# A change to a kernel

A Trainium2 kernel in raw Bass. Each change is traced through the code before it is run; then its result is given, and at the end why.

## The inputs

From the reference program:

~~~python
kernel_name = 'mk_gnn_resnorm_d2_gnn_r32_8f750e'
~~~

The reference program's inputs, by name, type and shape:

~~~text
x: float32 [3125, 64]
src: int32 [103125]
dst: int32 [103125]
L0_gnn_Wl: float32 [3, 64, 64]
L0_gnn_Wr: float32 [3, 64, 64]
L0_gnn_b: float32 [3, 64]
L1_gnn_Wi: float32 [128, 64]
L1_gnn_bi: float32 [128]
L1_gnn_Wq: float32 [4, 128, 128]
L1_gnn_bq: float32 [4, 128]
L1_gnn_Wk: float32 [4, 128, 128]
L1_gnn_bk: float32 [4, 128]
L1_gnn_Wv: float32 [4, 128, 128]
L1_gnn_bv: float32 [4, 128]
L1_gnn_Ws: float32 [4, 128, 128]
L1_gnn_bs: float32 [4, 128]
L1_gnn_Wbeta: float32 [4, 1, 384]
L1_gnn_ln_g: float32 [4, 128]
L1_gnn_ln_b: float32 [4, 128]
L1_gnn_W1: float32 [4, 512, 128]
L1_gnn_b1: float32 [4, 512]
L1_gnn_W2: float32 [4, 128, 512]
L1_gnn_b2: float32 [4, 128]
L1_gnn_Wo: float32 [64, 128]
L1_gnn_bo: float32 [64]
~~~

## The kernel

This version passes the check below. Parts that the changes do not touch are left out, as marked.

~~~python
from contextlib import ExitStack
import concourse.bass as bass
from concourse import mybir
ALU = mybir.AluOpType
ACT = mybir.ActivationFunctionType
AX = mybir.AxisListType
F32 = mybir.dt.float32
BF16 = mybir.dt.bfloat16
I32 = mybir.dt.int32
P = 128
DEBUG = False
def build(nc, t_in, out, dbg=None):
    N, D = t_in["x"].shape
    E = t_in["src"].shape[0]
    HID = t_in["wqkvs"].shape[1]
    LS, LT = t_in["wlr"].shape[0], t_in["wqkvs"].shape[0]
    FF = t_in["w1t"].shape[2]
    HEADS = 8
    DH = HID // HEADS
    VW = DH + 1
    KV = HID + HEADS * VW
    FC = FF // P
    T = -(-N // P)
    NP = T * P
    LAST = N - (T - 1) * P
    DUMMY = NP
    CH = 8
    CH_LOG = 3
    NB = 4
# ... lines 30 to 35 left out
    ZW = 512
    Z_STORES = 16 * (3 + -(-((E + CH) // ZW) // P))
    G = next(g for g in (5, 4, 3, 2, 1) if T % g == 0)
    SS = 64
    SC = SS // CH
    LO = 32
    HI = NP // LO
# ... lines 43 to 46 left out
    with ctx:
        def sb(name, shape, dt=F32):
            return ctx.enter_context(nc.sbuf_tensor(name, shape, dt))
# ... lines 50 to 53 left out
        def dram(name, shape, dt=F32):
            return nc.dram_tensor(name, shape, dt, kind="Internal").ap()
# ... lines 56 to 63 left out
        ident = sb("ident", [P, P])
# ... lines 65 to 81 left out
        pool_a = sb("pool_a", [P, NB * CH * KV])
# ... lines 83 to 91 left out
        s_next = pool_a[0:64, 6 * P:6 * P + 64]
        s_before = pool_a[:, 7 * P:8 * P]
        s_col = pool_a[:, 8 * P:8 * P + 8]
        s_place = pool_a[:, 8 * P + 8:8 * P + 9].bitcast(I32)
        s_src = pool_a[:, 8 * P + 9:8 * P + 10].bitcast(I32)
        disorder = sb("disorder", [P, 2])
        hot_hi = [pool_a[:, JB * 32 * u:JB * 32 * (u + 1)].bitcast(BF16).rearrange("p (j c) -> p j c", c=64) for u in range(2)]
        hot_lo = [pool_a[:, JB * 32 * (2 + u):JB * 32 * (3 + u)].bitcast(BF16).rearrange("p (j c) -> p j c", c=64) for u in range(2)]
        keys_bc = pool_a[:, 0:NP]
        greater = pool_a[:, NP:2 * NP]
        deg_nat = sb("deg_nat", [64, 64])
# ... lines 103 to 109 stand in the diff
        rec = sb("rec", [P, T, 4], I32)
        run_at = sb("run_at", [P, 1])
        run_i = sb("run_i", [P, NB, 1], I32)
        raw = sb("raw", [P, NB, CH], I32)
# ... lines 114 to 118 left out
        xs = pool_a[:, 0:NB * CH * D].rearrange("p (u s d) -> p u s d", u=NB, s=CH)
        kv = pool_a[:, :].rearrange("p (u s d) -> p u s d", u=NB, s=CH)
        xp = pool_b[:, 0:T * D].rearrange("p (t d) -> p t d", d=D)
        kvn = pool_b[:, :].rearrange("p (t d) -> p t d", d=KV)
        x0 = sb("x0", [P, T, D])
        agg = sb("agg", [P, D])
        part = sb("part", [P, D])
        cat = sb("cat", [P, P])
        catT = sb("catT", [P, P])
        wlr = sb("wlr", [P, LS, D])
# ... lines 129 to 146 stand in the diff
        arena = sb("arena", [P, 3, T, HID])
        h_all = arena[:, 0, :, :]
        q_all = arena[:, 1, :, :]
        r_all = arena[:, 2, :, :]
        y_all = sb("y_all", [P, T, D])
        q_t = sb("q_t", [P, HID])
        prod = sb("prod", [P, CH, HID])
# ... lines 154 to 158 left out
        wv = sb("wv", [P, 2, CH + 1, HEADS * VW])
        acc = sb("acc", [P, G, HEADS * VW])
        rden = sb("rden", [P, G, HEADS])
        tri = sb("tri", [P, G, 3, HID])
        gate = sb("gate", [P, 4, G])
        y = sb("y", [P, G, HID])
        stats = sb("stats", [P, T, 6])
        mv = sb("mv", [P, T, 2])
        std = sb("std", [P, T])
        rstd = sb("rstd", [P, T])
        h1 = sb("h1", [P, G, HID])
        hs = sb("hs", [P, G, HID])
        turned_work = sb("turned_work", [P, 2 * G * P + 2 * FC * P])
# ... lines 172 to 178 stand in the diff
            return base[:, at:at + n // 2].bitcast(BF16)
        cw = P * LO // 2
        in_a = 3 * T * HID // cw
        where = [(free_a, i * cw) for i in range(in_a)] + [(pool_a, 5 * LO * D // 2 + i * cw) for i in range(NC - in_a)]
        cnt = [half(space, at, P * LO)[0:HI, :].rearrange("a (d b) -> a d b", b=LO) for space, at in where[:NC]]
        xnat = pool_a[0:HI, 0:LO * D].rearrange("a (b f) -> a b f", b=LO)
        x3 = half(pool_a, LO * D, LO * 3 * D)[0:HI, :].rearrange("a (b c f) -> a b c f", b=LO, c=3)
        slot_f = pool_a[:, 0:T * SS].rearrange("p (t s) -> p t s", s=SS)
        slot_v = pool_a[:, T * SS:2 * T * SS].rearrange("p (t s) -> p t s", s=SS)
        raw64 = pool_a[:, 2 * T * SS:3 * T * SS].bitcast(I32).rearrange("p (t s) -> p t s", s=SS)
        slot_i = pool_a[:, 3 * T * SS:4 * T * SS].bitcast(I32).rearrange("p (t s) -> p t s", s=SS)
# ... lines 190 to 206 left out
        p_turn = psum[0:2]
        p_wide = psum[2:4]
        p_f2 = psum[4:6]
        p_acc = psum[6]
        p_t2 = psum[7]
        names = """const_pool const_dve dst_free dst_ld src_ld zero_st hot_ready hot_used hist_done
# ... lines 213 to 215 left out
            out_ready out_st past_wait ones_ready b1_done b1_used w1_ld kv_ready kv_st d_ready e_done z_ready z_done var_ready std_done h1_ready h1_turned h1T_ready f1_done g_done f2_done hs_ready hs_turned hT_ready proj_done x1_ready x1_turned xT_ready hi_done hi_ready gelu_done fvar_ready fstd_done h_saved w_ready sum_done acc_saved o_done
# ... lines 217 to 219 left out
        S = {n: sem(n) for n in names}
# ... lines 221 to 226 left out
        def base(eng, t):
            return eng.value_load(meta[0:1, bass.ds(t, 1)], min_val=0, max_val=GMAX)
        def disordered(eng):
            return eng.value_load(meta[0:1, 30:31], min_val=0, max_val=E)
        def chunk_total(eng):
            return eng.value_load(meta[0:1, T:T + 1], min_val=NB, max_val=GMAX)
# ... lines 233 to 238 stand in the diff
            sp.dma_start(src_run[0:E].rearrange("(a b) -> a b", a=625),
                         t_in["src"].rearrange("(a b) -> a b", a=625)).then_inc(S["src_ld"], 16)
            sp.dma_start(xtab[0:N, :], t_in["x"]).then_inc(S["src_ld"], 16)
            sp.wait_ge(S["dst_free"], 1)
            sp.dma_start(dst_i[0:P - 1, :], t_in["dst"][0:(P - 1) * EJ].rearrange("(p j) -> p j", j=EJ)).then_inc(S["dst_ld"], 16)
            sp.dma_start(dst_i[P - 1:P, 0:EL], t_in["dst"][(P - 1) * EJ:E].rearrange("(p j) -> p j", p=1)).then_inc(S["dst_ld"], 16)
            sp.dma_start(dnext[0:P - 1, :], t_in["dst"][1:(P - 1) * EJ + 1].rearrange("(p j) -> p j", j=EJ)).then_inc(S["next_ld"], 16)
            sp.dma_start(dnext[P - 1:P, 0:EL - 1], t_in["dst"][(P - 1) * EJ + 1:E].rearrange("(p j) -> p j", p=1)).then_inc(S["next_ld"], 16)
            sp.dma_start(src_i[0:P - 1, :], t_in["src"][0:(P - 1) * EJ].rearrange("(p j) -> p j", j=EJ)).then_inc(S["src_i_ld"], 16)
            sp.dma_start(src_i[P - 1:P, 0:EL], t_in["src"][(P - 1) * EJ:E].rearrange("(p j) -> p j", p=1)).then_inc(S["src_i_ld"], 16)
# ... lines 249 to 251 left out
            rows = n_tail // ZW
            for r in range(0, rows, P):
                m = min(P, rows - r)
                sp.dma_start(src_run[E + r * ZW:E + (r + m) * ZW].rearrange("(p j) -> p j", j=ZW), zi[0:m, :]).then_inc(S["zero_st"], 16)
# ... lines 256 to 275 stand in the diff
            sp.wait_ge(S["nat_st"], 48)
            sp.dma_start(keys_bc, natural[0:1, 0:NP].partition_broadcast(P)).then_inc(S["nat_ldb"], 16)
            for i in range(3):
                sp.dma_start(nat_row[:, i, :], natural[i, 0:NP].rearrange("(t p) -> t p", p=P)).then_inc(S["nat_ld"], 16)
# ... lines 280 to 283 left out
            def feed(sems, layers, before=None):
                ids_ld, rows_ld, chunk_done, gathered = sems
                sp.sem_inc(chunk_done, NB)
                with sp.Fori(0, layers) as layer:
                    if before:
                        before(layer)
                    with sp.Fori(0, total, NB) as g:
                        q = layer * total + g
                        k = q // NB
                        for u in range(NB):
                            wait_count(sp, chunk_done, q + (u + 1))
                            sp.dma_start(ids[:, u, :], slot_ids[bass.ds(g + u, 1), :, :].rearrange("a p s -> (a p) s")).then_inc(ids_ld[u], 16)
                            if u >= 2:
                                wait_count(sp, rows_ld[u - 2], 16 * CH * k + 16 * CH)
                                sp.sem_inc(gathered, 1)
                            else:
                                with sp.If(g > 0):
                                    wait_count(sp, rows_ld[u + NB - 2], 16 * CH * k)
                                    sp.sem_inc(gathered, 1)
                    kl = (layer + 1) * total // NB
                    for u in range(NB - 2, NB):
                        wait_count(sp, rows_ld[u], 16 * CH * kl)
                        sp.sem_inc(gathered, 1)
            def lists_by_chunk():
                with sp.Fori(0, total, NB) as g:
                    k = g // NB
                    for u in range(NB):
                        wait_count(sp, raw_ld[u], 16 * k + 16)
                        sp.sem_inc(S["raw_in"], 1)
# ... lines 313 to 316 left out
                    sp.sem_inc(S["ids_stored"], NB)
# ... lines 318 to 331 left out
            def counts_in():
                with sp.Fori(0, LS) as layer:
# ... lines 334 to 336 left out
                    sp.dma_start(xnat.rearrange("a b f -> a (b f)"), xtab[0:NP, :].rearrange("(a b) f -> a (b f)", b=LO)).then_inc(S["xnat_ld"], 16)
# ... lines 338 to 344 left out
            with sp.If(base(sp, 1) > SC):
                lists_by_chunk()
                feed(SG, LS)
            with sp.Else():
                lists_and_counts()
# ... lines 350 to 356 stand in the diff
        @block.gpsimd
        def _(pool):
            nc.gpsimd.iota(diff_i[:, :], pattern=[[1, P]], base=0, channel_multiplier=-1).then_inc(S["const_pool"], 1)
            nc.gpsimd.iota(iota64_i[:, :], pattern=[[1, P]], base=0, channel_multiplier=0).then_inc(S["const_pool"], 1)
# ... lines 361 to 381 left out
            def gather(sems, layer, table, rows):
# ... lines 383 to 393 left out
            def store(table, rows, ready, stored, count):
                for t in range(T):
                    wait_count(pool, ready, count * T + (t + 1))
                    pool.indirect_dma_start(table, bass.IndirectOffsetOnAxis(ap=posn[:, t, 0:1], axis=0),
                                            rows[:, t, :], None).then_inc(stored, 16)
                wait_count(pool, stored, count * (16 * T) + 16 * T)
# ... lines 400 to 419 left out
            store(kvtab, kvn, S["kv_ready"], S["kv_st"], 0)
            with pool.Fori(0, LT - 1) as layer:
                gather(TR, layer, kvtab, kv)
                all_read(TR, layer)
# ... lines 424 to 430 stand in the diff
        @block.vector
        def _(dve):
            nc.vector.memset(dst_i, -1)
# ... lines 434 to 439 stand in the diff
            nc.vector.tensor_scalar(ident[:, :], diff_i[:, :], 0.0, None, ALU.is_equal)
            nc.vector.tensor_scalar(upper[:, :], diff_i[:, :], 0.0, None, ALU.is_gt)
            nc.vector.tensor_copy(iota64[:, :], iota64_i[:, :])
            nc.vector.tensor_copy(iota8[:, :], iota64_i[:, 0:CH])
# ... lines 444 to 449 left out
            nc.vector.tensor_reduce(disorder[:, 0:1], dhi, AX.X, ALU.add)
# ... lines 451 to 470 left out
            nc.vector.tensor_reduce(rowsum[:, 0:1], p_hist[0:64, 0:64], AX.X, ALU.add).then_inc(S["pre_ready"], 1)
# ... lines 472 to 480 left out
            nc.vector.tensor_tensor(off_nat[:, :], off_nat[:, :], deg_nat[:, :], ALU.subtract).then_inc(S["nat_ready"], 1)
# ... lines 482 to 520 left out
            def mask_by_chunk():
                with dve.Fori(0, T) as t:
                    dve.drain()
                    nc.vector.tensor_copy(left[:, :], deg_pos[:, bass.ds(t, 1)])
                    with dve.Fori(base(dve, t), base(dve, t + 1)) as g:
# ... lines 526 to 535 left out
                        nc.vector.tensor_scalar(ids_out[:, bass.ds(u, 1), :], rawf[:, :], float(DUMMY), None, ALU.add).then_inc(S["ids_ready"], 1)
# ... lines 537 to 542 left out
            def sage_by_gather():
                with dve.Fori(0, LS) as layer:
                    with dve.Fori(0, T) as t:
                        dve.drain()
                        nc.vector.memset(agg[:, :], 0.0)
                        with dve.Fori(base(dve, t), base(dve, t + 1)) as g:
                            wait_count(dve, SG[3], layer * total + g + 1)
                            dve.drain()
                            nc.vector.tensor_reduce(part[:, :], xs[:, bass.ds(g % NB, 1), :, :].rearrange("p u s d -> p d (u s)"),
                                                    AX.X, ALU.add).then_inc(SG[2], 1)
# ... lines 553 to 677 left out
            for t in range(T):
                nc.vector.tensor_scalar(x0[:, t, :], x0[:, t, :], mv[:, t, 0:1], rstd[:, t:t + 1], ALU.subtract, ALU.mult)
            dve.drain()
            nc.vector.memset(kvn[:, :, :], 1.0)
            nc.vector.memset(ones_row[:, :], 1.0)
            dve.drain().then_inc(S["ones_ready"], 1)
            dve.wait_ge(S["b1_done"], 1)
            nc.vector.tensor_copy(b1_all[:, :], p_t2[:, 0:LT * FC])
            dve.drain().then_inc(S["b1_used"], 1)
            with dve.Fori(0, T // G) as j:
                nc.vector.tensor_copy(y[:, :, 0:D], x0[:, bass.ds(j * G, G), :])
# ... lines 689 to 697 stand in the diff
                u = g % NB
                wait_count(dve, TR[3], ql + 1)
                dve.drain()
                nc.vector.tensor_tensor(prod[:, :, :], kv[:, bass.ds(u, 1), :, 0:HID].rearrange("p u s d -> p (u s) d"),
                                        q_t[:, :].unsqueeze(1).to_broadcast((P, CH, HID)), ALU.mult)
                nc.vector.tensor_scalar(empty[:, :], ids[:, bass.ds(u, 1), :], float(DUMMY), NEG, ALU.is_equal, ALU.mult)
                dve.drain()
                nc.vector.tensor_reduce(score[:, :, 0:CH].rearrange("p h s -> p s h"),
                                        prod[:, :, :].rearrange("p s (h d) -> p s h d", d=DH), AX.X, ALU.add)
# ... lines 707 to 712 left out
                nc.vector.tensor_tensor(delta[:, bass.ds(g % 2, 1), :, :].rearrange("p a h s -> p (a h) s"), score[:, :, :],
                                        top[:, :].unsqueeze(2).to_broadcast((P, HEADS, CH + 1)), ALU.subtract).then_inc(S["d_ready"], 1)
                dve.drain()
                nc.vector.tensor_copy(score[:, :, CH], top[:, :])
            def weigh(g, ql):
                u, v = g % NB, g % 2
                wait_count(dve, S["e_done"], ql + 1)
                nc.vector.tensor_tensor(wv[:, bass.ds(v, 1), 0:CH, :].rearrange("p a s (h w) -> p (a s) h w", w=VW),
                                        kv[:, bass.ds(u, 1), :, HID:KV].rearrange("p u s (h w) -> p (u s) h w", w=VW),
                                        expo[:, bass.ds(v, 1), :, 0:CH].rearrange("p a h s -> p (a s) h").unsqueeze(3).to_broadcast((P, CH, HEADS, VW)),
                                        ALU.mult).then_inc(TR[2], 1)
                wait_count(dve, S["sum_done"], ql + 1)
                nc.vector.tensor_tensor(wv[:, bass.ds(v, 1), CH, :].rearrange("p a (h w) -> p (a h) w", w=VW),
# ... lines 726 to 744 stand in the diff
                accw = acc[:, :, :].rearrange("p i (h w) -> p i h w", w=VW)
                nc.vector.tensor_scalar(rden[:, :, :], accw[:, :, :, DH], 1e-16, None, ALU.add)
                nc.vector.tensor_copy(tri[:, :, 1, :], r_all[:, ts, :])
                dve.drain()
                nc.vector.reciprocal(rden[:, :, :], rden[:, :, :])
                dve.drain()
                for i in range(G):
                    nc.vector.tensor_tensor(tri[:, i, 0, :].rearrange("p (h w) -> p h w", w=DH), accw[:, i, :, 0:DH],
                                            rden[:, i, :].unsqueeze(2).to_broadcast((P, HEADS, DH)), ALU.mult)
                dve.drain()
                nc.vector.tensor_tensor(tri[:, :, 2, :], tri[:, :, 0, :], tri[:, :, 1, :], ALU.subtract)
# ... lines 756 to 774 left out
                for i in range(G):
                    nc.vector.bn_aggr(mv[:, i, :], stats[:, i, :])
                dve.drain()
                nc.vector.tensor_scalar(std[:, 0:G], mv[:, 0:G, 1], 1e-5, None, ALU.add)
                dve.drain().then_inc(S["var_ready"], 1)
                wait_count(dve, S["std_done"], m + 2)
                nc.vector.reciprocal(rstd[:, 0:G], std[:, 0:G])
                dve.drain()
                for i in range(G):
                    nc.vector.tensor_scalar(y[:, i, :], y[:, i, :], mv[:, i, 0:1], rstd[:, i:i + 1], ALU.subtract, ALU.mult)
                dve.drain()
                nc.vector.tensor_tensor(y[:, :, :], y[:, :, :], lng_bc[:, bass.ds(layer, 1), :].to_broadcast((P, G, HID)), ALU.mult)
# ... lines 787 to 828 stand in the diff
            def run_starts():
                act.sem_inc(S["ids_stored"], NB)
                with act.Fori(0, T) as t:
                    act.drain()
                    nc.scalar.activation(run_at[:, :], off_pos[:, bass.ds(t, 1)], ACT.Copy)
                    with act.Fori(base(act, t), base(act, t + 1)) as g:
                        wait_count(act, S["ids_stored"], g + 1)
                        act.drain()
                        nc.scalar.activation(run_i[:, bass.ds(g % NB, 1), :], run_at[:, :], ACT.Copy).then_inc(S["run_ready"], 1)
                        nc.scalar.activation(run_at[:, :], run_at[:, :], ACT.Copy, bias=float(CH))
            def counts_out():
                for k in range(PAIRS):
                    act.wait_ge(S["halves_turned"], k + 1)
                    nc.scalar.copy(halvesT[:, k, :, :].rearrange("p c d -> p (c d)"), psum[k % 2][:, 0:2 * P]).then_inc(S["halvesT_ready"], 1)
                act.sem_inc(S["cq_ready"], 2)
# ... lines 844 to 854 left out
            def turned_cats():
                with act.Fori(0, LS * T) as n:
                    wait_count(act, S["catt"], n + 1)
                    nc.scalar.copy(catT[:, :], p_t[:, 0:P]).then_inc(S["catc"], 1)
            with act.If(base(act, 1) > SC):
                run_starts()
                turned_cats()
            with act.Else():
                counts_out()
                turned_cats()
# ... lines 865 to 894 stand in the diff
                act.drain()
                nc.scalar.copy(b1[:, :], b1_all[:, bass.ds(layer * FC, FC)])
                with act.Fori(0, T // G) as j:
                    m = layer * (T // G) + j
                    for i in range(G):
                        t = j * G + i
                        with act.Fori(base(act, t), base(act, t + 1)) as g:
                            wait_count(act, S["d_ready"], layer * total + g + 1)
                            v = bass.ds(g % 2, 1)
                            nc.scalar.activation(expo[:, v, :, :].rearrange("p a h s -> p (a h s)"),
                                                 delta[:, v, :, :].rearrange("p a h s -> p (a h s)"), ACT.Exp)
# ... lines 906 to 932 stand in the diff
            zb = zeros[:, 0:32].bitcast(BF16)
            pe.sem_inc(S["hot_used"], 2)
            nc.tensor.matmul(p_hist[0:64, 0:64], zb, zb, start=True, stop=False)
            with pe.Fori(0, EJ // (2 * JB)) as i:
                for u in range(2):
                    wait_count(pe, S["hot_ready"], 2 * i + (u + 1))
                    for j in range(JB):
                        mm = nc.tensor.matmul(p_hist[0:64, 0:64], hot_hi[u][:, j, :], hot_lo[u][:, j, :], start=False, stop=False)
                    mm.then_inc(S["hot_used"], 1)
# ... lines 942 to 945 left out
            for i in range(3):
                nc.tensor.transpose(p_t[:, i * T:(i + 1) * T], nat_row[:, i, :], ident[0:T, 0:T]).then_inc(S["nat_turned"], 1)
            pe.wait_ge(S["deg_ready"], 1)
            nc.tensor.transpose(p_t[0:T, 0:P], deg_pos[:, :], ident[:, :]).then_inc(S["degT_done"], 1)
# ... lines 950 to 953 left out
            pe.wait_ge(S["w_ld"], W_LOADS)
            def product(layer, n):
                wait_count(pe, S["catp"], n + 1)
                nc.tensor.transpose(p_t[:, 0:P], cat[:, :], ident[:, :]).then_inc(S["catt"], 1)
                wait_count(pe, S["catc"], n + 1)
                nc.tensor.matmul(p_y[:, 0:D], catT[:, :], wlr[:, bass.ds(layer, 1), :], start=True, stop=True).then_inc(S["mm_done"], 1)
            def count_edges():
# ... lines 961 to 967 left out
                pe.sem_inc(S["hot2_used"], 2)
                with pe.Fori(0, PAIRS) as k:
                    for v in range(4):
                        wait_count(pe, S["hot2_ready"], 4 * k + (v + 1))
                        wait_count(pe, S["cq_ready"], 4 * k + (v + 1))
                        for d in range(Q):
                            for c in range(2):
                                rows = slice(SS * c, SS * c + SS)
                                mm = nc.tensor.matmul(psum[4 * (v % 2) + 2 * c + d // 16][0:HI, d % 16 * LO:(d % 16 + 1) * LO],
                                                      hots[v % 2][0][rows, d, :], hots[v % 2][1][rows, d, :], start=True, stop=True)
                        mm.then_inc(S["hot2_used"], 1)
            def aggregate():
                pe.sem_inc(S["big_done"], NC)
                with pe.Fori(0, LS) as layer:
                    wait_count(pe, S["x3_ready"], layer + 1)
                    with pe.Fori(0, T // G) as j:
                        for i in range(G):
                            n = layer * T + j * G + i
                            wait_count(pe, cnt_ld[i], (layer * (T // G) + j) * 16 + 16)
                            for b in range(LO):
                                mm = nc.tensor.matmul(p_big[i % 2][:, 0:3 * D], cnt[i][:, :, b], x3[:, b, :, :].rearrange("a c f -> a (c f)"),
                                                      start=(b == 0), stop=(b == LO - 1))
                            mm.then_inc(S["big_done"], 1)
# ... lines 991 to 994 left out
            with pe.If(disordered(pe) > 0):
                with pe.Fori(0, EJ) as j:
                    wait_count(pe, S["s_hot"], j + 1)
                    nc.tensor.transpose(psum[1][0:64, 0:P], s_a[:, 0:64], ident[:, :])
                    nc.tensor.transpose(psum[1][0:64, P:2 * P], s_b[:, 0:64], ident[:, :]).then_inc(S["s_turned"], 1)
# ... lines 1000 to 1004 left out
            with pe.If(base(pe, 1) > SC):
# ... lines 1006 to 1008 left out
            with pe.Else():
                count_edges()
                aggregate()
# ... lines 1012 to 1053 stand in the diff
                            for s in range(CH + 1):
# ... lines 1055 to 1079 stand in the diff
    from concourse import mybir as mb
    from concourse.bass_utils import run_bass_kernel_spmd as run
    a = {k: np.asarray(v) for k, v in inputs.items()}
    turned = lambda w: np.swapaxes(w, -1, -2)
    given = {
        "x": a["x"], "src": a["src"], "dst": a["dst"],
        "wlr": np.concatenate([a["L0_gnn_Wl"], a["L0_gnn_Wr"]], axis=1),
        "bl": a["L0_gnn_b"],
        "wi": a["L1_gnn_Wi"].T, "bi": a["L1_gnn_bi"][None],
        "wqkvs": np.concatenate([turned(a["L1_gnn_W" + c]) for c in "qkvs"], axis=2),
# ... lines 1090 to 1097 left out
    arrays, t_in = {}, {}
    for name, v in given.items():
        v = np.ascontiguousarray(v)
        arrays["in_" + name] = v
        t_in[name] = nc.dram_tensor("in_" + name, v.shape, mb.dt.from_np(v.dtype), kind="ExternalInput").ap()
# ... lines 1103 to 1107 left out
~~~

## The check

Each version is built for the chip and then run in the instruction-level simulator with its race detector on. The run must end, and the outputs must be finite and agree with the reference within bounds. A version can fail by a data race, a semaphore race, a deadlock, NaN or inf, wrong values, a read of memory that it has not written, or a refusal by the build. The simulator fills memory that was never written with NaN and refuses most reads of bytes that still belong to an earlier tile.

## Change 1, to the kernel above

~~~diff
--- before.py
+++ after.py
@@ -103,7 +103,7 @@
         off_nat = sb("off_nat", [64, 64])
         key_nat = sb("key_nat", [64, 64])
         rowsum = sb("rowsum", [64, 2])
-        nat_row = sb("nat_row", [T, 3, P])
+        nat_row = pool_a[0:T, 2 * NP:2 * NP + 3 * P].rearrange("t (c p) -> t c p", c=3)
         nat_col = sb("nat_col", [P, 3, T])
         rank_f = sb("rank_f", [P, T])
         rank_i = sb("rank_i", [P, T], I32)
@@ -129,18 +129,16 @@
         bl_bc = sb("bl_bc", [P, LS, D])
         floors = sb("floors", [P, LS])
         wi = sb("wi", [D, HID])
-        wqkvs = sb("wqkvs", [P, LT, 4 * HID])
+        wqkvs = sb("wqkvs", [P, LT + 1, 4 * HID])
         w1 = sb("w1", [P, FF])
         w2 = sb("w2", [P, LT, FC, HID])
-        wo = sb("wo", [P, D])
         bi_bc = sb("bi_bc", [P, HID])
         ones_row = sb("ones_row", [1, P])
-        bqkvs_row = sb("bqkvs_row", [1, LT, 4 * HID])
+        bqkvs_row = sb("bqkvs_row", [1, LT + 1, 4 * HID])
         b2_row = sb("b2_row", [1, LT, HID])
         wbeta_bc = sb("wbeta_bc", [P, LT, 3 * HID])
         lng_bc = sb("lng_bc", [P, LT, HID])
         lnb_bc = sb("lnb_bc", [P, LT, HID])
-        bo_bc = sb("bo_bc", [P, D])
         b1_row = sb("b1_row", [LT * FC, P])
         b1_all = sb("b1_all", [P, LT * FC])
         b1 = sb("b1", [P, FC])
@@ -172,7 +170,7 @@
         h1T = turned_work[:, 0:G * P]
         hT = turned_work[:, G * P:2 * G * P]
         gT = turned_work[:, 2 * G * P:].rearrange("p (u c k) -> p u c k", u=2, c=FC)
-        triw = turned_work[:, 0:G * 3 * HID].rearrange("p (i f) -> p i f", i=G)
+        triw = wv[:, :, :, :].rearrange("p a s f -> p (a s f)")[:, 0:G * 3 * HID].rearrange("p (i f) -> p i f", i=G)
         NC = G
         free_a = arena[:, :, :, :].rearrange("p a t d -> p (a t d)")
         def half(base, at, n):
@@ -233,6 +231,8 @@
         def wait_count(eng, semaphore, count):
             eng.wait_ge(semaphore, count)
             eng.sem_inc(S["past_wait"], 1)
+        def column(i):
+            return p_f2[i % 2][:, i // 2 * P:(i // 2 + 1) * P]
         block = ctx.enter_context(nc.Block())
         @block.sync
         def _(sp):
@@ -256,20 +256,20 @@
             sp.dma_start(src_run[E + rows * ZW:2 * E + CH].rearrange("(p j) -> p j", p=1), zi[0:1, 0:n_tail - rows * ZW]).then_inc(S["zero_st"], 16)
             sp.dma_start(xtab[N:NP + 1, :], zeros[0:NP + 1 - N, 0:D]).then_inc(S["zero_st"], 16)
             sp.dma_start(kvtab[DUMMY:DUMMY + 1, :], zeros[0:1, 0:KV]).then_inc(S["zero_st"], 16)
-            for tile, name in ((wlr, "wlr"), (wqkvs, "wqkvs")):
-                sp.dma_start(tile[:, :, :], t_in[name].rearrange("l k n -> k l n")).then_inc(S["w_ld"], 16)
+            sp.dma_start(wlr[:, :, :], t_in["wlr"].rearrange("l k n -> k l n")).then_inc(S["w_ld"], 16)
+            sp.dma_start(wqkvs[:, 0:LT, :], t_in["wqkvs"].rearrange("l k n -> k l n")).then_inc(S["w_ld"], 16)
+            sp.dma_start(wqkvs[:, LT, 0:D], t_in["wo"]).then_inc(S["w_ld"], 16)
             for layer in range(LT):
                 sp.dma_start(w2[:, layer, :, :], t_in["w2t"][layer].rearrange("(c k) n -> k c n", k=P)).then_inc(S["w_ld"], 16)
-            for tile, name in ((wi, "wi"), (wo, "wo")):
-                sp.dma_start(tile[:, :], t_in[name]).then_inc(S["w_ld"], 16)
+            sp.dma_start(wi[:, :], t_in["wi"]).then_inc(S["w_ld"], 16)
             sp.dma_start(b1_row[:, :], t_in["b1"].rearrange("l (c k) -> (l c) k", k=P)).then_inc(S["w_ld"], 16)
             for tile, name in ((bl_bc, "bl"), (wbeta_bc, "wbeta"), (lng_bc, "lng"), (lnb_bc, "lnb")):
                 flat = t_in[name].rearrange("(a l) n -> a (l n)", a=1)
                 sp.dma_start(tile[:, :, :].rearrange("p l n -> p (l n)"), flat.partition_broadcast(P)).then_inc(S["w_ld"], 16)
-            for tile, name in ((bqkvs_row, "bqkvs"), (b2_row, "b2")):
-                sp.dma_start(tile[:, :, :], t_in[name].rearrange("(a l) n -> a l n", a=1)).then_inc(S["w_ld"], 16)
-            for tile, name in ((bi_bc, "bi"), (bo_bc, "bo")):
-                sp.dma_start(tile[:, :], t_in[name].partition_broadcast(P)).then_inc(S["w_ld"], 16)
+            for tile, name in ((bqkvs_row[:, 0:LT, :], "bqkvs"), (b2_row[:, :, :], "b2")):
+                sp.dma_start(tile, t_in[name].rearrange("(a l) n -> a l n", a=1)).then_inc(S["w_ld"], 16)
+            sp.dma_start(bqkvs_row[:, LT, 0:D], t_in["bo"]).then_inc(S["w_ld"], 16)
+            sp.dma_start(bi_bc[:, :], t_in["bi"].partition_broadcast(P)).then_inc(S["w_ld"], 16)
             sp.wait_ge(S["nat_ready"], 1)
             for i, t in enumerate((key_nat, off_nat, deg_nat)):
                 sp.dma_start(natural[i, :].rearrange("(a b) -> a b", b=64), t[:, :]).then_inc(S["nat_st"], 16)
@@ -350,7 +350,7 @@
                 counts_in()
             sp.sem_inc(S["f1_done"], 1)
             def load_w1(layer):
-                wait_count(sp, S["f1_done"], layer * T + 1)
+                wait_count(sp, S["f1_done"], layer * T + G + 1)
                 sp.dma_start(w1[:, :], t_in["w1t"][bass.ds(layer, 1), :, :].rearrange("a k n -> (a k) n")).then_inc(S["w1_ld"], 16)
             feed(TR, LT, load_w1)
             sp.wait_ge(S["out_st"], 16 * T)
@@ -424,7 +424,7 @@
                 store(kvtab, kvn, S["kv_ready"], S["kv_st"], layer + 1)
             gather(TR, LT - 1, kvtab, kv)
             for t in range(T):
-                pool.wait_ge(S["out_ready"], t // G + 1)
+                pool.wait_ge(S["out_ready"], t + 1)
                 m = P if t < T - 1 else LAST
                 pool.indirect_dma_start(out, bass.IndirectOffsetOnAxis(ap=posn[0:m, t, 0:1], axis=0),
                                         y_all[0:m, t, :], None).then_inc(S["out_st"], 16)
@@ -434,6 +434,8 @@
             nc.vector.memset(src_i, 0)
             nc.vector.memset(dnext, 1 << 20).then_inc(S["dst_free"], 1)
             nc.vector.memset(zeros[:, :], 0.0).then_inc(S["const_dve"], 1)
+            nc.vector.memset(wqkvs[:, LT, D:4 * HID], 0.0)
+            nc.vector.memset(bqkvs_row[:, LT, D:4 * HID], 0.0)
             nc.vector.memset(floors[:, 0:LS - 1], 0.0)
             nc.vector.memset(floors[:, LS - 1:LS], -3.0e38)
             dve.wait_ge(S["const_pool"], 4)
@@ -689,9 +691,9 @@
                 dve.drain().then_inc(S["x1_ready"], 1)
                 wait_count(dve, S["hi_done"], j * G + G)
                 for i in range(G):
-                    nc.vector.tensor_tensor(h1[:, i, :], p_f2[i // 4][:, i % 4 * P:(i % 4 + 1) * P], bi_bc[:, :], ALU.add)
+                    nc.vector.tensor_tensor(h1[:, i, :], column(i), bi_bc[:, :], ALU.add)
                 dve.drain().then_inc(S["hi_ready"], 1)
-                wait_count(dve, S["hs_ready"], j + 1)
+                wait_count(dve, S["hs_ready"], j * G + G)
                 nc.vector.tensor_copy(h_all[:, bass.ds(j * G, G), :], hs[:, :, :])
                 dve.drain().then_inc(S["h_saved"], 1)
             def scores(g, ql, layer):
@@ -726,19 +728,33 @@
                                         p_acc[:, 0:HEADS * VW].rearrange("p (h w) -> p h w", w=VW),
                                         expo[:, bass.ds(v, 1), :, CH:CH + 1].rearrange("p a h s -> p (a h) s").to_broadcast((P, HEADS, VW)),
                                         ALU.mult).then_inc(S["w_ready"], 1)
-            def attend(j, layer):
+            def attend(j, layer, m):
                 first = base(dve, j * G)
-                with dve.Fori(j * G, j * G + G) as t:
+                for i in range(G):
+                    t = j * G + i
                     dve.drain()
                     nc.vector.tensor_copy(q_t[:, :], q_all[:, bass.ds(t, 1), :])
                     nc.vector.memset(score[:, :, CH], 2 * NEG)
                     with dve.Fori(base(dve, t), base(dve, t + 1)) as g:
                         ql = layer * total + g
                         scores(g, ql, layer)
-                        with dve.If(g > first):
+                        if i:
                             weigh(g + (2 * NB - 1), ql - 1)
+                        else:
+                            with dve.If(g > first):
+                                weigh(g + (2 * NB - 1), ql - 1)
+                    if i:
+                        with dve.If(j > 0):
+                            new_state((j * G + (i - 1 - G)).with_bounds(min_val=0, max_val=T - 1), i - 1, m)
                 last = base(dve, j * G + G)
                 weigh(last + (2 * NB - 1), layer * total + last - 1)
+                with dve.If(j > 0):
+                    new_state((j * G - 1).with_bounds(min_val=0, max_val=T - 1), G - 1, m)
+            def new_state(t, i, m):
+                wait_count(dve, S["f2_done"], m * G + (i + 1))
+                nc.vector.tensor_tensor(hs[:, i, :], column(i), h1[:, i, :], ALU.add)
+                dve.drain().then_inc(S["hs_ready"], 1)
+                nc.vector.tensor_copy(h_all[:, bass.ds(t, 1), :], hs[:, i, :])
             def gate_and_norm(j, layer, m):
                 ts = bass.ds(j * G, G)
                 wait_count(dve, S["acc_saved"], m * G + (G + 1))
@@ -787,42 +803,38 @@
                 dve.drain()
                 nc.vector.tensor_tensor(h1[:, :, :], y[:, :, :], lnb_bc[:, bass.ds(layer, 1), :].to_broadcast((P, G, HID)), ALU.add)
                 dve.drain().then_inc(S["h1_ready"], 1)
-            def new_states(j, m):
+            def new_states(m):
                 wait_count(dve, S["f2_done"], m * G + G)
                 for i in range(G):
-                    nc.vector.tensor_tensor(hs[:, i, :], p_f2[i // 4][:, i % 4 * P:(i % 4 + 1) * P], h1[:, i, :], ALU.add)
-                dve.drain().then_inc(S["hs_ready"], 1)
-                nc.vector.tensor_copy(h_all[:, bass.ds(j * G, G), :], hs[:, :, :])
-                dve.drain().then_inc(S["h_saved"], 1)
-            def output(j):
-                wait_count(dve, S["o_done"], j * G + G)
-                for i in range(G):
-                    nc.vector.tensor_tensor(y[:, i, 0:D], p_f2[i // 4][:, i % 4 * P:i % 4 * P + D], bo_bc[:, :], ALU.add)
-                dve.drain()
-                nc.vector.tensor_tensor(y[:, :, 0:D], y[:, :, 0:D], x0[:, bass.ds(j * G, G), :], ALU.add)
-                dve.drain()
-                for i in range(G):
-                    nc.vector.bn_stats(stats[:, i, :], y[:, i, 0:D])
-                dve.drain()
-                for i in range(G):
-                    nc.vector.bn_aggr(mv[:, i, :], stats[:, i, :])
-                dve.drain()
-                nc.vector.tensor_scalar(std[:, 0:G], mv[:, 0:G, 1], 1e-5, None, ALU.add)
-                dve.drain().then_inc(S["fvar_ready"], 1)
-                wait_count(dve, S["fstd_done"], j + 1)
-                nc.vector.reciprocal(rstd[:, 0:G], std[:, 0:G])
-                dve.drain()
-                for i in range(G):
-                    nc.vector.tensor_scalar(y_all[:, bass.ds(j * G + i, 1), :], y[:, i, 0:D], mv[:, i, 0:1], rstd[:, i:i + 1], ALU.subtract, ALU.mult)
-                dve.drain().then_inc(S["out_ready"], 1)
+                    nc.vector.tensor_tensor(hs[:, i, :], column(i), h1[:, i, :], ALU.add).then_inc(S["hs_ready"], 1)
+                dve.drain()
+                nc.vector.tensor_copy(h_all[:, T - G:T, :], hs[:, :, :])
             with dve.Fori(0, LT) as layer:
                 with dve.Fori(0, T // G) as j:
                     m = layer * (T // G) + j
-                    attend(j, layer)
+                    attend(j, layer, m)
                     gate_and_norm(j, layer, m)
-                    new_states(j, m)
-                    with dve.If(layer == LT - 1):
-                        output(j)
+                new_states(layer * (T // G) + T // G)
+            wait_count(dve, S["kv_ready"], (LT + 1) * T)
+            dve.drain()
+            nc.vector.tensor_scalar(y_all[:, :, :], q_all[:, :, 0:D], float(DH) ** 0.5, None, ALU.mult)
+            dve.drain()
+            nc.vector.tensor_tensor(y_all[:, :, :], y_all[:, :, :], x0[:, :, :], ALU.add)
+            dve.drain()
+            for t in range(T):
+                nc.vector.bn_stats(stats[:, t, :], y_all[:, t, :])
+            dve.drain()
+            for t in range(T):
+                nc.vector.bn_aggr(mv[:, t, :], stats[:, t, :])
+            dve.drain()
+            nc.vector.tensor_scalar(std[:, :], mv[:, :, 1], 1e-5, None, ALU.add)
+            dve.drain().then_inc(S["fvar_ready"], 1)
+            dve.wait_ge(S["fstd_done"], 1)
+            nc.vector.reciprocal(rstd[:, :], std[:, :])
+            dve.drain()
+            for t in range(T):
+                nc.vector.tensor_scalar(y_all[:, t, :], y_all[:, t, :], mv[:, t, 0:1], rstd[:, t:t + 1],
+                                        ALU.subtract, ALU.mult).then_inc(S["out_ready"], 1)
         @block.scalar
         def _(act):
             act.wait_ge(S["meta_ready"], 1)
@@ -865,30 +877,38 @@
             act.wait_ge(S["var_ready"], 1)
             nc.scalar.activation(std[:, :], std[:, :], ACT.Sqrt)
             act.drain().then_inc(S["std_done"], 1)
-            def turned(src, dst, name_in, name_out, m):
-                for i in range(G):
-                    wait_count(act, S[name_in], m * G + (i + 1))
-                    nc.scalar.copy(dst[:, i * P:(i + 1) * P], src[i % 2][:, 0:P]).then_inc(S[name_out], 1)
-            def projections(j, n0):
-                for i in range(G):
-                    wait_count(act, S["proj_done"], n0 + (i + 1))
-                    ts = bass.ds(j * G + i, 1)
-                    p = p_wide[i % 2]
-                    nc.scalar.activation(q_all[:, ts, :], p[:, 0:HID], ACT.Copy, scale=float(DH) ** -0.5)
-                    nc.scalar.activation(kvn[:, ts, 0:HID], p[:, HID:2 * HID], ACT.Copy)
-                    nc.scalar.activation(kvn[:, ts, HID:KV].rearrange("p a (h w) -> p (a h) w", w=VW)[:, :, 0:DH],
-                                         p[:, 2 * HID:3 * HID].rearrange("p (h w) -> p h w", w=DH), ACT.Copy)
-                    nc.scalar.activation(r_all[:, ts, :], p[:, 3 * HID:4 * HID], ACT.Copy)
-                    act.drain().then_inc(S["kv_ready"], 1)
+            def turned(i, src, dst, name_in, name_out, m):
+                wait_count(act, S[name_in], m * G + (i + 1))
+                nc.scalar.copy(dst[:, i * P:(i + 1) * P], src[:, 0:P]).then_inc(S[name_out], 1)
+            def projections(i, t, m, bank):
+                wait_count(act, S["proj_done"], m * G + (i + 1))
+                ts = bass.ds(t, 1)
+                p = p_wide[bank]
+                nc.scalar.activation(q_all[:, ts, :], p[:, 0:HID], ACT.Copy, scale=float(DH) ** -0.5)
+                nc.scalar.activation(kvn[:, ts, 0:HID], p[:, HID:2 * HID], ACT.Copy)
+                nc.scalar.activation(kvn[:, ts, HID:KV].rearrange("p a (h w) -> p (a h) w", w=VW)[:, :, 0:DH],
+                                     p[:, 2 * HID:3 * HID].rearrange("p (h w) -> p h w", w=DH), ACT.Copy)
+                nc.scalar.activation(r_all[:, ts, :], p[:, 3 * HID:4 * HID], ACT.Copy)
+                act.drain().then_inc(S["kv_ready"], 1)
+            def gelus(i, m):
+                wait_count(act, S["f1_done"], m * G + (i + 2))
+                if i >= 2:
+                    wait_count(act, S["f2_done"], m * G + (i - 1))
+                for c in range(FC):
+                    nc.scalar.activation(gT[:, i % 2, c, :], p_wide[i % 2][:, c * P:(c + 1) * P], ACT.Gelu, bias=b1[:, c:c + 1])
+                act.drain().then_inc(S["g_done"], 1)
+            def state_on(i, t, m):
+                turned(i, p_turn[i % 2], hT, "hs_turned", "hT_ready", m)
+                projections(i, t, m, i % 2)
             with act.Fori(0, T // G) as j:
                 for i in range(G):
                     wait_count(act, S["x1_turned"], j * G + (i + 1))
                     nc.scalar.copy(h1T[0:D, i * P:(i + 1) * P], p_turn[i % 2][0:D, 0:P]).then_inc(S["xT_ready"], 1)
                 wait_count(act, S["hi_ready"], j + 1)
                 nc.scalar.activation(hs[:, :, :], h1[:, :, :], ACT.Gelu)
-                act.drain().then_inc(S["hs_ready"], 1)
-                turned(p_turn, hT, "hs_turned", "hT_ready", j)
-                projections(j, j * G)
+                act.drain().then_inc(S["hs_ready"], G)
+                for i in range(G):
+                    state_on(i, j * G + i, j)
             act.wait_ge(S["b1_used"], 1)
             total = chunk_total(act)
             with act.Fori(0, LT) as layer:
@@ -906,27 +926,29 @@
                             act.drain().then_inc(S["e_done"], 1)
                         wait_count(act, S["sum_done"], layer * total + base(act, t + 1) + 1)
                         nc.scalar.copy(acc[:, i, :], p_acc[:, 0:HEADS * VW]).then_inc(S["acc_saved"], 1)
+                        with act.If(j > 0):
+                            turned(i, p_turn[0], h1T, "h1_turned", "h1T_ready", m)
+                            gelus(i, m)
+                            if i:
+                                state_on(i - 1, (t - 1 - G).with_bounds(min_val=0, max_val=T - 1), m + (T // G - 1))
+                            if i == G - 1:
+                                state_on(i, (t - G).with_bounds(min_val=0, max_val=T - 1), m + (T // G - 1))
                     wait_count(act, S["z_ready"], m + 1)
                     nc.scalar.activation(gate[:, 1, :], gate[:, 0, :], ACT.Exp, scale=-1.0)
                     act.drain().then_inc(S["z_done"], 1)
                     wait_count(act, S["var_ready"], m + 2)
                     nc.scalar.activation(std[:, 0:G], std[:, 0:G], ACT.Sqrt)
                     act.drain().then_inc(S["std_done"], 1)
-                    turned(p_turn, h1T, "h1_turned", "h1T_ready", m)
-                    for i in range(G):
-                        wait_count(act, S["f1_done"], m * G + (i + 2))
-                        if i >= 2:
-                            wait_count(act, S["f2_done"], m * G + (i - 1))
-                        for c in range(FC):
-                            nc.scalar.activation(gT[:, i % 2, c, :], p_wide[i % 2][:, c * P:(c + 1) * P], ACT.Gelu, bias=b1[:, c:c + 1])
-                        act.drain().then_inc(S["g_done"], 1)
-                    turned(p_turn, hT, "hs_turned", "hT_ready", m + T // G)
-                    with act.If(layer < LT - 1):
-                        projections(j, m * G + T)
-                    with act.Else():
-                        wait_count(act, S["fvar_ready"], j + 1)
-                        nc.scalar.activation(std[:, 0:G], std[:, 0:G], ACT.Sqrt)
-                        act.drain().then_inc(S["fstd_done"], 1)
+                m = layer * (T // G) + (T // G - 1)
+                for i in range(G):
+                    turned(i, p_turn[i % 2], h1T, "h1_turned", "h1T_ready", m + 1)
+                for i in range(G):
+                    gelus(i, m + 1)
+                for i in range(G):
+                    state_on(i, T - G + i, m + T // G)
+            act.wait_ge(S["fvar_ready"], 1)
+            nc.scalar.activation(std[:, :], std[:, :], ACT.Sqrt)
+            act.drain().then_inc(S["fstd_done"], 1)
         @block.tensor
         def _(pe):
             pe.wait_ge(S["const_dve"], 2)
@@ -1012,42 +1034,56 @@
             nc.tensor.transpose(p_t2[:, 0:LT * FC], b1_row[:, :], ident[0:LT * FC, 0:LT * FC]).then_inc(S["b1_done"], 1)
             pe.wait_ge(S["ones_ready"], 1)
             pe.sem_inc(S["acc_saved"], 1)
+            for name in ("h1_turned", "h1T_ready", "f1_done", "g_done", "f2_done"):
+                pe.sem_inc(S[name], G)
             nc.tensor.matmul(p_acc[:, 0:HEADS * VW], ident[:, :], zeros[:, 0:HEADS * VW], start=True, stop=True).then_inc(S["sum_done"], 1)
-            def turn(states, name_in, name_out, copied, m, rows=P):
-                wait_count(pe, S[name_in], m + 1)
+            def turn(i, states, bank, name_in, count, name_out, rows=P):
+                wait_count(pe, S[name_in], count)
+                nc.tensor.transpose(p_turn[bank][0:rows, 0:P], states[:, i, 0:rows], ident[:, :]).then_inc(S[name_out], 1)
+            def project(i, layer, m, bank):
+                wait_count(pe, S["hT_ready"], m * G + (i + 1))
+                nc.tensor.matmul(p_wide[bank][:, :], ones_row[:, :], bqkvs_row[:, bass.ds(layer, 1), :], start=True, stop=False)
+                nc.tensor.matmul(p_wide[bank][:, :], hT[:, i * P:(i + 1) * P], wqkvs[:, bass.ds(layer, 1), :],
+                                 start=False, stop=True).then_inc(S["proj_done"], 1)
+            def project_all(layer, m):
                 for i in range(G):
                     if i >= 2:
-                        wait_count(pe, S[copied], m * G + (i - 1))
-                    nc.tensor.transpose(p_turn[i % 2][0:rows, 0:P], states[:, i, 0:rows], ident[:, :]).then_inc(S[name_out], 1)
-            def project(layer, m):
-                turn(hs, "hs_ready", "hs_turned", "hT_ready", m)
-                for i in range(G):
-                    wait_count(pe, S["hT_ready"], m * G + (i + 1))
-                    if i >= 2:
-                        wait_count(pe, S["kv_ready"], m * G + (i - 1))
-                    nc.tensor.matmul(p_wide[i % 2][:, :], ones_row[:, :], bqkvs_row[:, bass.ds(layer, 1), :], start=True, stop=False)
-                    nc.tensor.matmul(p_wide[i % 2][:, :], hT[:, i * P:(i + 1) * P], wqkvs[:, bass.ds(layer, 1), :],
-                                     start=False, stop=True).then_inc(S["proj_done"], 1)
-            def column(i, width):
-                return p_f2[i // 4][:, i % 4 * P:i % 4 * P + width]
-            with pe.Fori(0, T // G) as j:
-                turn(y, "x1_ready", "x1_turned", "xT_ready", j, rows=D)
-                for i in range(G):
-                    wait_count(pe, S["xT_ready"], j * G + (i + 1))
-                    nc.tensor.matmul(column(i, HID), h1T[0:D, i * P:(i + 1) * P], wi[:, :], start=True, stop=True).then_inc(S["hi_done"], 1)
-                project(0, j)
+                        wait_count(pe, S["hT_ready"], m * G + (i - 1))
+                    turn(i, hs, i % 2, "hs_ready", m * G + (i + 1), "hs_turned")
+                    if i >= 3:
+                        wait_count(pe, S["kv_ready"], m * G + (i - 2))
+                    if i:
+                        project(i - 1, layer, m, (i - 1) % 2)
+                wait_count(pe, S["kv_ready"], m * G + (G - 2))
+                project(G - 1, layer, m, (G - 1) % 2)
+            def inner(i, m):
+                wait_count(pe, S["h1T_ready"], m * G + (i + 1))
+                for c in range(FC):
+                    mm = nc.tensor.matmul(p_wide[i % 2][:, c * P:(c + 1) * P], w1[:, c * P:(c + 1) * P], h1T[:, i * P:(i + 1) * P],
+                                          start=True, stop=True)
+                mm.then_inc(S["f1_done"], 1)
             def outer(i, layer, m):
                 wait_count(pe, S["g_done"], m * G + (i + 1))
-                nc.tensor.matmul(column(i, HID), ones_row[:, :], b2_row[:, bass.ds(layer, 1), :], start=True, stop=False)
+                nc.tensor.matmul(column(i), ones_row[:, :], b2_row[:, bass.ds(layer, 1), :], start=True, stop=False)
                 for c in range(FC):
-                    mm = nc.tensor.matmul(column(i, HID), gT[:, i % 2, c, :], w2[:, bass.ds(layer, 1), c, :], start=False, stop=(c == FC - 1))
+                    mm = nc.tensor.matmul(column(i), gT[:, i % 2, c, :], w2[:, bass.ds(layer, 1), c, :], start=False, stop=(c == FC - 1))
                 mm.then_inc(S["f2_done"], 1)
+            with pe.Fori(0, T // G) as j:
+                for i in range(G):
+                    if i >= 2:
+                        wait_count(pe, S["xT_ready"], j * G + (i - 1))
+                    turn(i, y, i % 2, "x1_ready", j + 1, "x1_turned", rows=D)
+                for i in range(G):
+                    wait_count(pe, S["xT_ready"], j * G + (i + 1))
+                    nc.tensor.matmul(column(i), h1T[0:D, i * P:(i + 1) * P], wi[:, :], start=True, stop=True).then_inc(S["hi_done"], 1)
+                project_all(0, j)
             total = chunk_total(pe)
             with pe.Fori(0, LT) as layer:
                 wait_count(pe, S["w1_ld"], 16 * layer + 16)
                 with pe.Fori(0, T // G) as j:
                     m = layer * (T // G) + j
-                    with pe.Fori(j * G, j * G + G) as t:
+                    for i in range(G):
+                        t = j * G + i
                         wait_count(pe, S["acc_saved"], layer * T + t + 1)
                         with pe.Fori(base(pe, t), base(pe, t + 1)) as g:
                             wait_count(pe, S["w_ready"], layer * total + g + 1)
@@ -1055,25 +1091,30 @@
                                 mm = nc.tensor.matmul(p_acc[:, 0:HEADS * VW], ident[:, :], wv[:, bass.ds(g % 2, 1), s, :],
                                                       start=(s == 0), stop=(s == CH))
                             mm.then_inc(S["sum_done"], 1)
-                    turn(h1, "h1_ready", "h1_turned", "h1T_ready", m)
-                    for i in range(G):
-                        if i >= 2:
-                            wait_count(pe, S["g_done"], m * G + (i - 1))
-                        wait_count(pe, S["h1T_ready"], m * G + (i + 1))
-                        for c in range(FC):
-                            mm = nc.tensor.matmul(p_wide[i % 2][:, c * P:(c + 1) * P], w1[:, c * P:(c + 1) * P], h1T[:, i * P:(i + 1) * P],
-                                                  start=True, stop=True)
-                        mm.then_inc(S["f1_done"], 1)
-                        if i:
-                            outer(i - 1, layer, m)
-                    outer(G - 1, layer, m)
-                    with pe.If(layer < LT - 1):
-                        project((layer + 1).with_bounds(min_val=1, max_val=LT - 1), m + T // G)
-                    with pe.Else():
-                        turn(hs, "hs_ready", "hs_turned", "hT_ready", m + T // G)
-                        for i in range(G):
-                            wait_count(pe, S["hT_ready"], (m + T // G) * G + (i + 1))
-                            nc.tensor.matmul(column(i, D), hT[:, i * P:(i + 1) * P], wo[:, :], start=True, stop=True).then_inc(S["o_done"], 1)
+                        with pe.If(j > 0):
+                            nxt = m + (T // G - 1)
+                            turn(i, h1, 0, "h1_ready", m, "h1_turned")
+                            inner(i, m)
+                            outer(i, layer, m)
+                            if i:
+                                turn(i - 1, hs, (i - 1) % 2, "hs_ready", nxt * G + i, "hs_turned")
+                                project(i - 1, layer + 1, nxt, (i - 1) % 2)
+                            if i == G - 1:
+                                turn(i, hs, i % 2, "hs_ready", nxt * G + i + 1, "hs_turned")
+                                project(i, layer + 1, nxt, i % 2)
+                m = layer * (T // G) + (T // G - 1)
+                for i in range(G):
+                    if i >= 2:
+                        wait_count(pe, S["h1T_ready"], m * G + (G + i - 1))
+                    turn(i, h1, i % 2, "h1_ready", m + 1, "h1_turned")
+                for i in range(G):
+                    if i >= 2:
+                        wait_count(pe, S["g_done"], m * G + (G + i - 1))
+                    inner(i, m + 1)
+                    if i:
+                        outer(i - 1, layer, m + 1)
+                outer(G - 1, layer, m + 1)
+                project_all(layer + 1, m + T // G)
 def kernel(**inputs):
     import numpy as np
     import concourse.bacc as bacc
~~~

### Trace

1. The diff in order.
- `nat_row` becomes a view of `pool_a` at columns 2*NP to 2*NP+3*P.
- `wqkvs` and `bqkvs_row` gain a slab LT for wo and bo. `wo` and `bo_bc` go.
- `triw` moves from `turned_work` to `wv`. `column(i)` selects bank i%2 of `p_f2`.
- The SP weight loads are rewritten, and `load_w1` waits G higher.
- Pool waits `out_ready` per tile. DVE clears the rest of slab LT.
- DVE `attend` is unrolled over i and calls `new_state` for the previous group. `new_states` runs at the layer's end, and the output is computed once from `q_all`.
- ACT and PE run the feed-forward and projection of group j-1 inside group j, with a tail per layer. PE pre-increments five semaphores by G.

2. `nat_row`. With slots of SS=64, `slot_i` ends at 4*T*64 = 256T, and 2*NP is also 256T, so the view starts just past the slots. `greater` ends at 2*NP. The first writer is SP's `nat_ld` DMA, behind `nat_st` >= 48, hence behind `nat_ready`. DVE gives that after reducing `p_hist`, so hot tiles are already read. The end, 256T+384, must fit 8448 columns (KV=264). `meta[0:1, 30:31]` beside `meta[.., T]` implies T below 30, giving at most 7808. A `cnt` view can overlap it, but counts derive from the ranks taken from the turned rows. The lines of that middle stage are left out; no printed line conflicts.

3. `W_LOADS`. Before: 2+LT+2+1+4+2+2 = 13+LT. After: 3+LT+1+1+4+2+1+1 = 13+LT. Equal.

4. Slab LT. Are columns D to 512 written before PE reads them? DVE memsets both, and PE waits `ones_ready`, set by a later DVE drain. Columns 0:D come by DMA under `w_ld`. The sides are disjoint, and index `layer + 1` is at most LT, in bounds. Net space: +2048+2048-256-256-1536 = +2048 bytes a partition. The total cannot be formed from the printed lines.

5. `triw` in `wv`: G*3*HID is at most 1920, against 2*9*136 = 2448. Could PE still be reading `wv`? `gate_and_norm` waits `acc_saved` >= m*G+G+1; with PE's initial 1 that means all G copies, hence all sums. The next `weigh` follows on DVE past several drains. Closed.

6. Shifted counts. PE adds G to `h1_turned`, `h1T_ready`, `f1_done`, `g_done`, `f2_done`. At layer 0, j=1, m=1, group 0 uses base G: `inner(0)` gives `f1_done` = 1 (SP) + G + 1 = G+2, what `gelus(0,1)` awaits (`m*G+(i+2)`). The layer tail uses m+1 = (layer+1)*T/G, and the next layer's j=1 uses one more, so the series has no gap. `h1_ready` >= m at j is group m-1's increment. `load_w1(layer)` waits layer*T+G+1, exactly all earlier inners. At layer 0 it needs both SP's 1 and PE's G, so no partial meeting.

7. `hs_ready`: ACT gives G a group in the first phase, T in all. At layer 0, j=1, i=1, PE waits nxt*G+i = T+1, met by `new_state(..., 0, 1)`. DVE's `h_saved` wait becomes j*G+G, which matches. The drain incrementing by G is a multi-unit engine increment; the Trainium skill says compute semaphores go by 1. `sem_inc(.., NB)` shows multi-unit counting is accepted on sequencers, but whether `then_inc(.., G)` on a drain is accepted is builder behaviour; a small open risk.

8. Deadlock, j>0. The last chunk of tile 0 is weighed at tile 1's first chunk, which needs `e_done` of tile 0, already given by ACT's loop. Then PE sums, ACT saves, PE turns `h1` 0, ACT copies, PE `inner(0)`, ACT gelu, PE `outer(0)`. ACT at i=0 waits for no state, so it goes on to tile 1's exps. DVE ends tile 1 with `new_state(0)`, whose `f2_done` is already coming. At tile 1, whose last chunk is weighed in tile 2, PE turns state 0 (ready) and projects it while ACT does `state_on(0)`. At i=G-1 DVE does `new_state(G-2)`, `weigh(last)`, `new_state(G-1)`; PE's `outer(G-1)` precedes its turn of G-1. No cycle.

9. Tail deadlock. PE `inner(2)` waits gelu 0; `outer(0)` follows `inner(1)`; `gelus(2)` waits `f2_done` for `outer(0)`. In `project_all` at i=3, PE waits `hT_ready` 2, which ACT gives after `projections(0)`, whose product PE issued at i=1. At i=4 it waits `hT_ready` 3, after `projections(1)`, whose product came at i=2. The final one waits G-2. No cycle.

10. `p_wide`. In the loop `project(i-1)` fills bank (i-1)%2, and the next `inner(i+1)` writes that same bank with no `kv_ready` wait. Can it overwrite? `inner(i+1)` waits `h1T_ready` m*G+i+2, given by ACT's `turned(i+1)`. ACT's queue is strict FIFO, and `state_on(i-1)` with its `act.drain()` precedes it, so the reads are done. `project(i-1)` over `inner(i-1)`'s bank: `outer(i-1)` waited `g_done`. In `project_all`, bank reuse at distance 2 is guarded by `kv_ready` i-2. Closed.

11. `p_turn`. `h1` goes to bank 0; the turn of `hs` into bank 0 at i=1 follows `outer(1)`, whose `g_done` implies the copy. Each `project` waits `hT_ready` before the next turn. Tail turns wait i-1 for i>=2. Closed.

12. `p_f2`. `outer(i+1)` uses the other bank while DVE reads column i. `outer(i+2)` returns to that bank, but PE at iteration i+1 waited `hs_ready` for state i. In the tail, DVE reads only after `m * G + G`. `start=True` clears a bank's bits, not data, and no other accumulation is open there. No collision.

13. SBUF reuse. `hs[:, i]` is rewritten after `f2_done` of the new group; PE's matmuls complete in order, so old turns are done. `gT[0]` and `gT[1]` are reused after `inner` of the new group, behind all old outers. For j>0 `h1` is rewritten only after `new_state(G-1)`, and at j=0 of a later layer after the previous layer's `new_states`. `q_all` and `r_all` of group j-1 are overwritten after `h1_ready` of that group, behind their DVE reads. `kvn` is overwritten only after this layer's gathers, which follow the completed `kvtab` store. In `attend` the `h_all` copies are followed by the drain that starts the next tile or, for state G-2, by the one in `new_state(G-1)`; the last one before `gate_and_norm` writes group j-1 only.

14. Removed increments: `h_saved` per group and `o_done`. Every printed `o_done` wait goes too, and no printed line waits on `h_saved`.

15. Output. `q_all` holds (h·wo + bo)*DH^-0.5, undone by `float(DH) ** 0.5`, then x0 is added. `kv_ready` reaches (LT+1)*T from T first-phase plus LT*T projections. `stats`, `mv`, `std` have T columns. `fvar_ready` and `fstd_done` are each 1. Each of the T final instructions adds 1 to `out_ready`; Pool waits t+1. The zero weights leave finite values in `kvn` and `r_all`, unread.

16. Weighing. No fault is found. The riskiest access is `inner(i+1)` writing the `p_wide` bank of `project(i-1)`; it is closed by ACT's order of `state_on(i - 1, ...)` before the next `turned(i, p_turn[0], ...)`. What remains open is the SBUF total, the increment by G on a drain, and the unprinted preprocessing beside `nat_row`. The forecast is a pass.

Verdict before the run: it passes the check (chance of passing: 82 in 100).

### Result

The version passed the check.

## Why change 1 passed

A near version deadlocked:

~~~text
DeadlockException: Deadlock detected!
simulate(): machine quiescent with 5 timeline(s) still parked — deadlock:
  Core 0: ACT waits for PE, PE waits for ACT.
  The program has branches, so an instruction said to be still to come may never run.
  Core 0: ACT is stuck at I-4456 (EventSemaphore, just before kernel.py:887): proj_done (Sem162) is 0 and must be >= 1. PE I-6347 (Matmult, kernel.py:1046) would add 1, but comes 8 instructions after I-6335, where PE is stuck; 14 more instructions would add to it.
[cut]
~~~

From that version to this one:

~~~diff
--- before.py
+++ after.py
@@ -1051,8 +1051,10 @@
                         wait_count(pe, S["hT_ready"], m * G + (i - 1))
                     turn(i, hs, i % 2, "hs_ready", m * G + (i + 1), "hs_turned")
-                for i in range(G):
-                    if i >= 2:
-                        wait_count(pe, S["kv_ready"], m * G + (i - 1))
-                    project(i, layer, m, i % 2)
+                    if i >= 3:
+                        wait_count(pe, S["kv_ready"], m * G + (i - 2))
+                    if i:
+                        project(i - 1, layer, m, (i - 1) % 2)
+                wait_count(pe, S["kv_ready"], m * G + (G - 2))
+                project(G - 1, layer, m, (G - 1) % 2)
             def inner(i, m):
                 wait_count(pe, S["h1T_ready"], m * G + (i + 1))
~~~

The easiest place to break was `project_all`. The change makes ACT finish each state before the next: `state_on` runs `turned(i, ...)` and then `projections(i, ...)`, which waits for `proj_done`. PE must therefore issue product 0 before any wait that needs ACT's second copy.

In this version PE issues `project(i - 1, layer, m, (i - 1) % 2)` inside the turning loop. The wait at i=3 for `hT_ready` 2 comes after product 0 (issued at i=1), and the wait at i=4 for 3 comes after product 1 (i=2). The `kv_ready` waits, i-2 in the loop and G-2 at the end, cover reuse of each `p_wide` bank.

The near version made all G turns first. ACT copied state 0 and waited for `proj_done`, "0 and must be >= 1". The only value this fits is the first group's. PE likely stood at i=3, waiting for `hT_ready` 2, with the first `project` still ahead: the message puts the matmul 8 instructions after I-6335. One plus 14 adding instructions is 15, three sites of G=5, so i=3 exists.

Before the change ACT copied all G states before any projection, so turning all first was safe. The rule, that a wait needs its increment issued ahead of the other engine's block, comes from the code and the message.

On a chip. No chip run of this version is shown, and a pass in the simulator leaves that open.

The trace in hindsight. Step 9 decided it: "whose product PE issued at i=1" is exactly the placement that the near version lacked, and its counts for i=3 and i=4 recount correctly. Step 10 closes the bank reuse that goes with it.

Step 7 is false in "DVE's `h_saved` wait becomes j*G+G". The line is `wait_count(dve, S["hs_ready"], j * G + G)`; DVE increments `h_saved`. The count is right.

Step 13 is false in "`kvn` is overwritten only after this layer's gathers". `state_on` writes `kvn` from j=1 on, while the gathers of later tiles are still to come. The reuse is safe because those gathers read `kvtab`, and the `store` that reads `kvn` ends with a wait for `stored` before Pool starts this layer's gathers.

The pass settles, for the build and simulator, the SBUF total of step 4 and the drain increment by G of step 7. It also shows no fault from the `nat_row` placement of step 2, which leaned on left-out preprocessing and on a bound on T inferred from `meta`.

To carry over. When a change makes the copying engine interleave copy and product wait per item, check that the matmul engine issues item i's product before it waits for a later item's copy, and run the loop to the largest i, since here the cycle appears only at i=3.
